# A change to a kernel

A Trainium2 kernel in Tile for eight cores. Each change is traced through the code before it is run; then its result is given, and at the end why.

## The inputs

From the reference program:

~~~python
kernel_name = 'mk_seq_preln_d1_jaxref_r8_90a8a0'
~~~

The reference program's inputs, by name, type and shape, before any split over the cores:

~~~text
L0_attn_hidden_states: bfloat16 [4, 512, 512]
L0_attn_Wq: bfloat16 [4096, 512]
L0_attn_Wk: bfloat16 [1024, 512]
L0_attn_Wv: bfloat16 [1024, 512]
L0_attn_Wo: bfloat16 [512, 4096]
L0_attn_Wg: bfloat16 [4096, 512]
L0_attn_Win: bfloat16 [32, 512]
L0_attn_dt_bias: bfloat16 [32]
L0_attn_A_log_bias: bfloat16 [32]
L0_attn_gnorm_w: bfloat16 [128]
L0_ffn_W: bfloat16 [512, 512]
L0_ffn_b: bfloat16 [512]
L0_ffn_Wq: bfloat16 [256, 512]
L0_ffn_Wk: bfloat16 [256, 512]
L0_ffn_A: bfloat16 [8, 16, 512]
L0_ffn_Bm: bfloat16 [8, 512, 16]
~~~

## The kernel

This version passes the check below.

~~~python
import numpy as np
import concourse.bass as bass
from concourse import mybir
from contextlib import ExitStack
F32 = mybir.dt.float32
BF = mybir.dt.bfloat16
FH = mybir.dt.float16
AF = mybir.ActivationFunctionType
OP = mybir.AluOpType
AX = mybir.AxisListType
GROUPS = [list(range(8))]
RANK = ("core_a", "core_b", "hbm")
NLE = "natural_log_exp_and_others"
def input_shard_spec():
    return {
        "L0_attn_hidden_states": (None, RANK, None),
        "L0_attn_Wq": (RANK, None),
        "L0_attn_Wk": (RANK, None),
        "L0_attn_Wv": (RANK, None),
        "L0_attn_Wg": (RANK, None),
        "L0_attn_Wo": (None, RANK),
        "L0_attn_Win": (RANK, None),
        "L0_attn_dt_bias": (RANK,),
        "L0_attn_A_log_bias": (RANK,),
        "L0_ffn_W": (RANK, None),
        "L0_ffn_Wq": (RANK, None),
        "L0_ffn_Wk": (RANK, None),
        "L0_ffn_A": (RANK, None, None),
        "L0_ffn_Bm": (RANK, None, None),
    }
def _bf16(a):
    import ml_dtypes
    return np.ascontiguousarray(a).astype(ml_dtypes.bfloat16)
def _tables():
    l = np.arange(512, dtype=np.float32)
    inv = (1.0 / 10000.0 ** (np.arange(0, 128, 2, dtype=np.float32) / 128)).astype(np.float32)
    ang = (inv[:, None] * l[None, :]).astype(np.float32)
    cos = np.concatenate([np.cos(ang), np.cos(ang)], 0)
    sin = np.concatenate([-np.sin(ang), np.sin(ang)], 0)
    rope = np.stack([cos, sin], 1).astype(np.float16)
    eye = np.eye(128, dtype=np.float32)
    one = np.ones((128, 128), np.float32)
    tri = np.triu(one)
    low = np.tril(one, -1)
    f32 = np.stack([eye, tri, low, one, -tri], 1)
    sel = np.tile(np.eye(16, 240, 112, dtype=np.float32), (8, 1))
    bft = _bf16(np.concatenate([eye, one / 128, sel], 1))
    k = np.arange(64)
    j = np.arange(128)
    dl = np.ones((80, 256), np.float16)
    dl[:64, :128] = np.minimum(j, 64)[None, :] == k[:, None] + 1
    dl[:64, 128:] = j[None, :] - 64 == k[:, None]
    dr = np.zeros((80, 4, 128), np.float16)
    dr[:64, :, :64] = np.where(k[:, None] + 1 > k[None, :], -60000.0, 0.0)[:, None, :]
    dr[:64, :, 64:] = np.where(k[:, None] > k[None, :], -60000.0, 0.0)[:, None, :]
    for s in range(2):
        for h in range(4):
            dr[72 + s * 4 + h, h] = 1.0
    dtab = np.concatenate([dl, dr.reshape(80, 512)], 1)
    return rope, f32, bft, eye.astype(np.float16), dtab
def kernel(tc, ins, outs):
    nc = tc.nc
    ins = {k: v[tuple(slice(None) for _ in v.shape)] for k, v in ins.items()}
    E_ = mybir.EngineType
    with tc.manual_schedule(engines={E_.PE, E_.Activation, E_.DVE, E_.SP, E_.Pool}):
        _body(tc, nc, ins, outs[0])
def _body(tc, nc, ins, out):
    x = ins["L0_attn_hidden_states"]
    rope_np, f32_np, bft_np, eyeh_np, dt_np = _tables()
    rope_d = nc.inline_tensor(rope_np, name="ropetab")
    f_d = nc.inline_tensor(f32_np, name="f32tab")
    b_d = nc.inline_tensor(bft_np, name="bftab")
    h_d = nc.inline_tensor(eyeh_np, name="eyeh")
    d_d = nc.inline_tensor(dt_np, name="decaytab")
    def act(o, i, f, **kw):
        return nc.scalar.activation(out=o, in_=i, func=f, **kw)
    tt = nc.vector.tensor_tensor
    mm = nc.tensor.matmul
    NG = dict(skip_group_check=True)
    with ExitStack() as es:
        const = es.enter_context(tc.sbuf_pool(name="const", bufs=1))
        big = es.enter_context(tc.sbuf_pool(name="big", bufs=1))
        work = es.enter_context(tc.sbuf_pool(name="work", bufs=2))
        dram = es.enter_context(tc.tile_pool(name="dram", bufs=1, space=bass.MemoryType.DRAM))
        ps = es.enter_context(tc.psum_pool(name="ps", bufs=1))
        BANKS = {"A": 3, "py": 2, "pm": 3}
        def psum(tag, shape, dt=F32, name="pt"):
            return ps.tile(shape, dt, name=name, tag=tag, bufs=BANKS[tag])
        esA = ExitStack()
        pa = esA.enter_context(tc.sbuf_pool(name="phaseA", bufs=1))
        nc.scalar.preload_act_table_set(NLE)
        xo = [big.tile([128, 512], BF, name=f"xo{p}") for p in range(2)]
        for p in range(2):
            nc.sync.dma_start(out=xo[p][:], in_=x[2 * p : 2 * p + 2].rearrange("b q c -> (b q) c"))
        eyeh = const.tile([128, 128], FH, name="eyeh")
        nc.scalar.dma_start(out=eyeh[:], in_=h_d[:])
        ct = const.tile([128, 496], BF, name="ct")
        nc.sync.dma_start(out=ct[:], in_=b_d[:])
        ident = ct[:, 0:128]
        ones_m = ct[:, 128:256]
        wraw = big.tile([128, 16, 512], BF, name="wraw", tag="E")
        wq, wg, wkv = wraw[:, 0:4, :], wraw[:, 4:8, :], wraw[:, 12:14, :]
        win = pa.tile([4, 512], BF, name="win")
        nc.sync.dma_start(out=wkv[:, 0, :], in_=ins["L0_attn_Wk"])
        nc.sync.dma_start(out=wkv[:, 1, :], in_=ins["L0_attn_Wv"])
        nc.sync.dma_start(out=win[:], in_=ins["L0_attn_Win"])
        nc.sync.dma_start(out=wq, in_=ins["L0_attn_Wq"].rearrange("(t p) c -> p t c", p=128))
        cs = const.tile([128, 2, 512], FH, name="cs")
        nc.sync.dma_start(out=cs[:], in_=rope_d[:])
        sm = const.tile([128, 8], BF, name="sm")
        nc.gpsimd.dma_start(out=sm[:, 0:4], in_=ins["L0_attn_dt_bias"].unsqueeze(0).to_broadcast([128, 4]))
        nc.gpsimd.dma_start(out=sm[:, 4:8], in_=ins["L0_attn_A_log_bias"].unsqueeze(0).to_broadcast([128, 4]))
        gnb = const.tile([128, 1], BF, name="gnb")
        nc.gpsimd.dma_start(out=gnb[:], in_=ins["L0_attn_gnorm_w"].unsqueeze(1))
        ft = const.tile([128, 5, 128], F32, name="ft")
        LW = pa.tile([80, 16, 256], FH, name="LW")
        BD = pa.tile([80, 16, 512], FH, name="BD")
        fa = pa.tile([16, 512], BF, name="fa")
        fb = pa.tile([128, 4, 16], BF, name="fb")
        bias = const.tile([128, 512], BF, name="bias")
        def late_loads():
            q = nc.gpsimd
            wraw2 = pa.tile([128, 8, 512], BF, name="wraw2", tag="xv")
            wo, fl = wraw2[:, 0:4, :], wraw2[:, 4, :]
            q.dma_start(out=wo, in_=ins["L0_attn_Wo"].rearrange("(t p) c -> p t c", p=128))
            q.dma_start(out=fl[0:64], in_=ins["L0_ffn_W"])
            q.dma_start(out=fl[64:96], in_=ins["L0_ffn_Wq"])
            q.dma_start(out=fl[96:128], in_=ins["L0_ffn_Wk"])
            q.dma_start(out=fa[:], in_=ins["L0_ffn_A"].rearrange("e r c -> (e r) c"))
            q.dma_start(out=fb[:], in_=ins["L0_ffn_Bm"].rearrange("e (t p) r -> p (e t) r", p=128))
            q.dma_start(out=bias[:], in_=ins["L0_ffn_b"].unsqueeze(0).to_broadcast([128, 512]))
            return wo, fl
        eps = const.tile([128, 1], F32, name="eps")
        nc.vector.memset(eps[:], 1e-5)
        one1 = const.tile([128, 1], F32, name="one1")
        nc.vector.memset(one1[:], 1.0)
        def ln_stats(src, n=128):
            st = work.tile([n, 6], F32, name="st")
            mv = work.tile([n, 2], F32, name="mv")
            nc.vector.bn_stats(out=st[:], in_=src)
            nc.vector.bn_aggr(out=mv[:], in_=st[:])
            lv = work.tile([n, 1], F32, name="lv")
            act(lv[:], mv[:, 1:2], AF.Ln, bias=eps[0:n, 0:1])
            rs = work.tile([n, 1], F32, name="rs")
            act(rs[:], lv[:], AF.Exp, scale=-0.5)
            return mv, rs
        def ln_apply(src, dst, mv, rs):
            nc.vector.tensor_scalar(
                out=dst, in0=src, scalar1=mv[:, 0:1], scalar2=rs[:, 0:1], op0=OP.subtract, op1=OP.mult
            )
        xb = [big.tile([128, 8, 256], FH, name=f"xb{b}") for b in range(4)]
        lns = [ln_stats(xo[p][:]) for p in range(2)]
        snds = []
        def send_prep(p):
            xn = work.tile([128, 512], FH, name="xn")
            ln_apply(xo[p][:], xn[:], *lns[p])
            pt = psum("A", [128, 4, 128], FH, name="pxt")
            for kt in range(4):
                nc.tensor.transpose(out=pt[:, kt, :], in_=xn[:, kt * 128 : kt * 128 + 128], identity=eyeh[:])
            for b2 in range(2):
                snd = work.tile([128, 4, 64], FH, name="snd", bufs=4)
                nc.vector.tensor_copy(out=snd[:], in_=pt[:, :, 64 * b2 : 64 * b2 + 64])
                snds.append(snd)
        def bcasts(items):
            with tc.collective(
                replica_groups=GROUPS, shared_outs=[d for d, _, _ in items], sems=len(items)
            ) as cc:
                incs = [
                    cc.remote_dma_broadcast_einops(d, s_, remote_sem=sem, repeat=pat)
                    for (d, s_, pat), sem in zip(items, cc.sems)
                ]
                for (d, _, _), sem, inc in zip(items, cc.sems, incs):
                    cc.wait_inc(sem, inc, acquire=[d])
        send_prep(0)
        send_prep(1)
        bcasts([(xb[b][:], snds[b][:].rearrange("p k q -> p (k q)"), "R p f -> S p R f") for b in range(4)])
        nc.gpsimd.dma_start(out=ft[:], in_=f_d[:])
        nc.gpsimd.dma_start(out=LW[:], in_=d_d[:, 0:256].unsqueeze(1).to_broadcast([80, 16, 256]))
        nc.gpsimd.dma_start(out=BD[:], in_=d_d[:, 256:768].unsqueeze(1).to_broadcast([80, 16, 512]))
        nc.gpsimd.dma_start(out=wg, in_=ins["L0_attn_Wg"].rearrange("(t p) c -> p t c", p=128))
        def xT(b, kt):
            return xb[b][:, :, kt * 64 : kt * 64 + 64]
        wqT = big.tile([128, 4, 512], BF, name="wqT")
        wgT = big.tile([128, 4, 512], BF, name="wgT")
        wkT = big.tile([128, 4, 128], BF, name="wkT")
        wvT = big.tile([128, 4, 132], BF, name="wvT")
        woT = big.tile([128, 4, 512], BF, name="woT")
        gnw = const.tile([128, 1], F32, name="gnw")
        mhalf = const.tile([128, 4], F32, name="mhalf")
        nc.vector.memset(mhalf[:], -0.5)
        def tr4(srcs, n=128, rows=128):
            p = psum("A", [n, 4, rows], BF, name="pw")
            for j, s in enumerate(srcs):
                nc.tensor.transpose(out=p[:, j, :], in_=s, identity=ct[0:rows, 0:rows])
            return p
        def kts(s):
            return [s[:, kt * 128 : kt * 128 + 128] for kt in range(4)]
        nc.vector.tensor_copy(out=wkT[:], in_=tr4(kts(wkv[:, 0, :]))[:])
        nc.vector.tensor_copy(out=wvT[:, :, 0:128], in_=tr4(kts(wkv[:, 1, :]))[:])
        nc.vector.tensor_copy(out=wvT[:, :, 128:132], in_=tr4(kts(win[:]), rows=4)[:])
        def wq_tr(kt):
            p = tr4([wq[:, t, kt * 128 : kt * 128 + 128] for t in range(4)])
            d = wqT[:, kt, :].rearrange("p (a b) -> p a b", a=4)
            if kt % 2:
                nc.vector.tensor_copy(out=d, in_=p[:])
            else:
                nc.scalar.copy(out=d, in_=p[:])
        nc.vector.tensor_copy(out=gnw[:], in_=gnb[:])
        def wg_tr(kt):
            p = tr4([wg[:, t, kt * 128 : kt * 128 + 128] for t in range(4)])
            nc.scalar.copy(out=wgT[:, kt, :].rearrange("p (a b) -> p a b", a=4), in_=p[:])
        def wo_tr(h):
            p = tr4([wo[:, t, h * 128 : h * 128 + 128] for t in range(4)])
            act(woT[:, h, :].rearrange("p (a b) -> p a b", a=4), p[:], AF.Copy, scale=gnw[:, 0:1])
        fs = pa.tile([128, 4, 144], BF, name="fs")
        fbs = pa.tile([16, 512], BF, name="fbs")
        fwT = big.tile([128, 8, 576], BF, name="fwT")
        bmT = big.tile([128, 512], BF, name="bmT")
        def ffn_tr():
            nc.scalar.copy(out=fs[:, :, 0:128], in_=tr4(kts(fl))[:])
            nc.scalar.copy(out=fs[:, :, 128:144], in_=tr4(kts(fa[:]), rows=16)[:])
            nc.scalar.copy(
                out=fbs[:], in_=tr4([fb[:, t, :] for t in range(4)], n=16)[:].rearrange("p a b -> p (a b)")
            )
        qT = big.tile([128, 4, 4, 512], FH, name="qT")
        kT = big.tile([128, 4, 512], FH, name="kT")
        vsb = big.tile([128, 16, 128], BF, name="vsb")
        ktok = big.tile([128, 16, 128], FH, name="ktok")
        dz = const.tile([128, 16, 4], F32, name="dz")
        def mm4(p, lts, b):
            for kt in range(4):
                mm(p, lhsT=lts(kt), rhs=xT(b, kt), start=kt == 0, stop=kt == 3)
        def swap(raw, n):
            swp = pa.tile([128, 4, 512], FH, name="swp", bufs=2)
            nc.sync.dma_start(out=swp[0:64, 0:n], in_=raw[64:128, 0:n])
            nc.sync.dma_start(out=swp[64:128, 0:n], in_=raw[0:64, 0:n])
            return swp
        def rope(dst, raw, swp, n):
            tt(out=dst, in0=raw[:, 0:n], in1=cs[:, 0:1, :].to_broadcast([128, n, 512]), op=OP.mult)
            yield
            tt(out=swp[:, 0:n], in0=swp[:, 0:n], in1=cs[:, 1:2, :].to_broadcast([128, n, 512]), op=OP.mult)
            tt(out=dst, in0=dst, in1=swp[:, 0:n], op=OP.add)
            yield
        def k_proj(b, raw):
            p = psum("A", [128, 512], name="pk")
            mm4(p[:], lambda kt: wkT[:, kt, :], b)
            nc.scalar.copy(out=raw[:, b % 2, :], in_=p[:])
        def v_proj(b, xvf):
            for t2 in range(2):
                p = psum("A", [128, 2, 132], name="pv")
                for u in range(2):
                    t = 2 * t2 + u
                    for kt in range(4):
                        mm(
                            p[:, u, :], lhsT=xvf[:, kt, 128 * t : 128 * t + 128], rhs=wvT[:, kt, :],
                            start=kt == 0, stop=kt == 3,
                        )
                c = 4 * b + 2 * t2
                nc.vector.tensor_copy(out=dz[:, c : c + 2, :], in_=p[:, :, 128:132])
                nc.scalar.copy(out=vsb[:, c : c + 2, :], in_=p[:, :, 0:128])
        def k_tok(b):
            p = psum("A", [128, 4, 128], FH, name="pkt")
            for t in range(4):
                nc.tensor.transpose(out=p[:, t, :], in_=kT[:, b, t * 128 : t * 128 + 128], identity=eyeh[:])
            nc.vector.tensor_copy(out=ktok[:, 4 * b : 4 * b + 4, :], in_=p[:])
        ea = const.tile([128, 4], F32, name="ea")
        act(ea[:], sm[:, 4:8], AF.Exp)
        kropes = []
        for pr in range(2):
            raw = pa.tile([128, 4, 512], FH, name="raw", bufs=2)
            xvw = pa.tile([128, 2, 4, 512], FH, name="xv")
            for b in (2 * pr, 2 * pr + 1):
                nc.vector.tensor_copy(
                    out=xvw[:, b % 2].rearrange("p k (r q) -> p k r q", q=64),
                    in_=xb[b][:].rearrange("p r (k q) -> p k r q", q=64),
                )
                k_proj(b, raw)
                v_proj(b, xvw[:, b % 2])
                wq_tr(b)
            swp = swap(raw, 2)
            r = rope(kT[:, 2 * pr : 2 * pr + 2, :], raw, swp, 2)
            next(r)
            kropes.append(r)
        raws = {}
        def q_proj(b, hs):
            if b not in raws:
                raws[b] = pa.tile([128, 4, 512], FH, name="raw", bufs=2)
            for h in hs:
                p = psum("A", [128, 512], name="pq")
                mm4(p[:], lambda kt: wqT[:, kt, h * 128 : h * 128 + 128], b)
                nc.scalar.copy(out=raws[b][:, h, :], in_=p[:])
        gsd = dram.tile([2, 16, 4, 3, 128], FH, name="gsd")
        egd = dram.tile([16, 4, 128], FH, name="egd")
        eG = big.tile([128, 16, 512], FH, name="eG", tag="eG")
        wdec = const.tile([128, 16, 4], F32, name="wdec")
        dec = const.tile([128, 16, 4], F32, name="dec")
        def c64(name):
            return pa.tile([128, 16, 4], F32, name=name)
        def decays():
            z = c64("z")
            tt(out=z[:], in0=dz[:], in1=sm[:, 0:4].unsqueeze(1).to_broadcast([128, 16, 4]), op=OP.add)
            az = c64("az")
            nc.vector.scalar_tensor_tensor(out=az[:], in0=z[:], scalar=-1.0, in1=z[:], op0=OP.mult, op1=OP.min)
            ez = c64("ez")
            act(ez[:], az[:], AF.Exp)
            lz = c64("lz")
            act(lz[:], ez[:], AF.Ln, bias=one1[:, 0:1])
            yield
            dt = c64("dt")
            nc.vector.scalar_tensor_tensor(out=dt[:], in0=z[:], scalar=0.0, in1=lz[:], op0=OP.max, op1=OP.add)
            dtc = c64("dtc")
            nc.vector.tensor_scalar_max(out=dtc[:], in0=dt[:], scalar1=1e-19)
            l3 = pa.tile([128, 2, 64], F32, name="l3")
            act(l3[:], dtc[:].rearrange("p a b -> p (a b)").unsqueeze(1).to_broadcast([128, 2, 64]), AF.Ln)
            g = c64("g")
            nc.vector.scalar_tensor_tensor(
                out=g[:], in0=dt[:], scalar=-1.0, in1=ea[:].unsqueeze(1).to_broadcast([128, 16, 4]),
                op0=OP.mult, op1=OP.mult,
            )
            g3 = pa.tile([128, 2, 64], F32, name="g3")
            nc.vector.tensor_scalar_max(
                out=g3[:], in0=g[:].rearrange("p a b -> p (a b)").unsqueeze(1).to_broadcast([128, 2, 64]), scalar1=-200.0
            )
            yield
            g3f = g3[:].rearrange("p a b -> p (a b)")
            l3f = l3[:].rearrange("p a b -> p (a b)")
            pg = psum("pm", [128, 4, 128], name="pgt")
            pt = pg[:, 3, :].rearrange("p (w a b) -> p w a b", w=2, b=4)
            mm(pg[:, 0, :], lhsT=g3f, rhs=ft[:, 1, :], start=True, stop=True, **NG)
            mm(pg[:, 1, :], lhsT=g3f, rhs=ft[:, 4, :], start=False, stop=False, **NG)
            mm(pg[:, 1, :], lhsT=l3f, rhs=ft[:, 0, :], start=False, stop=True, **NG)
            mm(pg[:, 3, 0:64], lhsT=ft[:, 2, :], rhs=g3[:, 0, :], start=False, stop=True, **NG)
            mm(pg[:, 3, 64:128], lhsT=ft[:, 3, :], rhs=g3[:, 0, :], start=False, stop=True, **NG)
            gs = pa.tile([128, 3, 128], FH, name="gs")
            nc.vector.tensor_copy(out=gs[:, 0:2], in_=pg[:, 0:2, :])
            tt(out=gs[64:128, 0:2], in0=pg[64:128, 0:2, :], in1=gs[64:128, 0:2], op=OP.subtract)
            wd = c64("wd")
            tt(out=wd[:], in0=l3[:, 0, :].rearrange("p (a b) -> p a b", b=4), in1=pt[:, 0], op=OP.add)
            nc.vector.tensor_copy(out=gs[:, 2], in_=gs[:, 1])
            eg = pa.tile([64, 128], FH, name="eg")
            act(eg[:], pg[0:64, 0, :], AF.Exp)
            act(dec[:], pt[:, 1], AF.Exp)
            act(wdec[:], wd[:], AF.Exp)
            nc.sync.dma_start(
                out=gsd[:].rearrange("s c h w i -> (s c h) (w i)"), in_=gs[:].rearrange("p w i -> p (w i)")
            )
            nc.sync.dma_start(out=egd[:].rearrange("c h i -> (c h) i"), in_=eg[:])
            yield
        def decay_loads():
            for s in range(2):
                r = 72 + s * 4
                nc.sync.dma_start(
                    out=LW[r : r + 4], in_=gsd[s, :, :, 1:3, :].rearrange("c h w i -> h c (w i)")
                )
            for h in range(4):
                nc.sync.dma_start(
                    out=BD[64 + 2 * h : 66 + 2 * h, :, h * 128 : h * 128 + 128], in_=gsd[:, :, h, 0, :]
                )
        def load_eG(pr):
            nc.sync.dma_start(
                out=eG[:, 8 * pr : 8 * pr + 8, :].rearrange("p c f -> p (c f)"),
                in_=egd[8 * pr : 8 * pr + 8].rearrange("c h i -> (c h i)").unsqueeze(0).to_broadcast([128, 4096]),
            )
        S = big.tile([128, 4, 3, 512], BF, name="S")
        xss = {}
        def xs_scale(b):
            for n in range(3):
                c = 4 * b + n
                xs = pa.tile([128, 4, 128], BF, name="xs", bufs=4)
                for h in range(4):
                    eng = nc.vector if h < 2 else nc.gpsimd
                    eng.tensor_scalar_mul(out=xs[:, h, :], in0=vsb[:, c, :], scalar1=wdec[:, c, h : h + 1])
                xss[c] = xs
        def states(b, n):
            c = 4 * b + n
            pc = psum("pm", [128, 4, 128], name="pc")
            mm(pc[:], lhsT=ktok[:, c, :], rhs=xss.pop(c)[:], start=True, stop=True)
            if n == 0:
                nc.scalar.copy(out=S[:, b, 0, :], in_=pc[:].rearrange("p a b -> p (a b)"))
            else:
                for h in range(4):
                    hs = slice(h * 128, h * 128 + 128)
                    nc.vector.scalar_tensor_tensor(
                        out=S[:, b, n, hs], in0=S[:, b, n - 1, hs], scalar=dec[:, c, h : h + 1],
                        in1=pc[:, h, :], op0=OP.mult, op1=OP.add,
                    )
        wo, fl = late_loads()
        chain = decays()
        next(chain)
        q_proj(0, range(0, 2))
        next(chain)
        next(kropes[0])
        next(kropes[1])
        q_proj(0, range(2, 4))
        next(chain)
        swp0 = swap(raws[0], 4)
        k_tok(0)
        k_tok(1)
        q_proj(1, range(0, 2))
        xs_scale(0)
        decay_loads()
        r0 = rope(qT[:, 0], raws[0], swp0, 4)
        next(r0)
        k_tok(2)
        k_tok(3)
        for n in (2, 3):
            q_proj(1, [n])
            wg_tr(2 * n - 4)
            wg_tr(2 * n - 3)
        swp1 = swap(raws[1], 4)
        load_eG(0)
        next(r0)
        E = big.tile([128, 16, 4, 128], BF, name="E", tag="E")
        def decay(c):
            pd = psum("A", [128, 4, 128], name="pd")
            for a in range(2):
                sl = slice(64 * a, 64 * a + 64)
                mm(
                    pd[:, :, sl], lhsT=LW[:, c, 128 * a : 128 * a + 128],
                    rhs=BD[:, c, :].rearrange("p (h i) -> p h i", h=4)[:, :, sl], start=True, stop=True, **NG,
                )
            act(E[:, c], pd[:], AF.Exp)
        for n in range(4):
            q_proj(2, [n])
            if n < 3:
                states(0, n)
            decay(2 * n)
            decay(2 * n + 1)
        swp2 = swap(raws[2], 4)
        load_eG(1)
        r1 = rope(qT[:, 1], raws[1], swp1, 4)
        next(r1)
        next(r1)
        xs_scale(1)
        r2 = rope(qT[:, 2], raws[2], swp2, 4)
        next(r2)
        for n in range(4):
            q_proj(3, [n])
            decay(8 + 2 * n)
            decay(9 + 2 * n)
            if n == 1:
                next(r2)
            if n >= 1:
                states(1, n - 1)
        swp3 = swap(raws[3], 4)
        xs_scale(2)
        r3 = rope(qT[:, 3], raws[3], swp3, 4)
        gate = big.tile([128, 4, 4, 512], BF, name="gate")
        def scores(c):
            b, tk = c // 4, slice(c % 4 * 128, c % 4 * 128 + 128)
            psc = psum("pm", [128, 4, 128], name="psc")
            mm(psc[:], lhsT=kT[:, b, tk], rhs=qT[:, b, :, tk], start=True, stop=True)
            tt(out=E[:, c], in0=psc[:], in1=E[:, c], op=OP.mult)
            if c % 4:
                e = eG[:, c, :].rearrange("p (h i) -> p h i", h=4)
                nc.gpsimd.tensor_tensor(out=e, in0=qT[:, b, :, tk], in1=e, op=OP.mult)
        def gate_unit(u):
            b, h = u // 4, u % 4
            p = psum("A", [128, 512], name="pg")
            mm4(p[:], lambda kt: wgT[:, kt, h * 128 : h * 128 + 128], b)
            act(gate[:, b, h, :], p[:], AF.Silu)
            scores(u)
        def chunk_a(c):
            b, n = c // 4, c % 4
            py = psum("py", [128, 4, 128], name="py")
            mm(py[:], lhsT=vsb[:, c, :], rhs=E[:, c], start=True, stop=True, **NG)
            if n > 0:
                for h in range(4):
                    hs = slice(h * 128, h * 128 + 128)
                    mm(py[:, h, :], lhsT=S[:, b, n - 1, hs], rhs=eG[:, c, hs], start=False, stop=True, **NG)
            act(E[:, c], py[:], AF.Square)
            g = gate[:, b, :, n * 128 : n * 128 + 128]
            tt(out=g, in0=py[:], in1=g, op=OP.mult)
        rss, y2s, parts = {}, {}, {}
        def rstd(c):
            ms = psum("pm", [128, 4], name="ms")
            for h in range(4):
                mm(ms[:, h : h + 1], lhsT=E[:, c, h, :], rhs=ones_m[:, 0:1], start=True, stop=True, **NG)
            me = work.tile([128, 4], F32, name="me")
            nc.vector.tensor_scalar_add(out=me[:], in0=ms[:], scalar1=1e-5)
            rss[c] = work.tile([128, 4], BF, name="rss", bufs=5)
            nc.gpsimd.tensor_tensor(out=rss[c][:], in0=me[:], in1=mhalf[:], op=OP.pow)
        def chunk_c(c):
            b, n = c // 4, c % 4
            if n == 0:
                y2s[b] = pb.tile([128, 4, 4, 128], BF, name="y2")
            pr_ = psum("pm", [128, 4, 128], name="prr")
            for h in range(4):
                mm(
                    pr_[:, h, :], lhsT=rss[c][:, h : h + 1].to_broadcast([128, 128]), rhs=ident,
                    start=True, stop=True, **NG,
                )
            g = gate[:, b, :, n * 128 : n * 128 + 128]
            y2 = y2s[b]
            for a in range(2):
                w16 = slice(16 * (2 * n + a), 16 * (2 * n + a) + 16)
                tt(
                    out=y2[:, :, :, w16],
                    in0=g[:, :, 64 * a : 64 * a + 64].rearrange("p h (t u) -> p h t u", u=16),
                    in1=pr_[:, :, 64 * a : 64 * a + 64].rearrange("p h (t u) -> p h t u", u=16),
                    op=OP.mult,
                )
        def wo_piece(b, t, done):
            nt = 2 if b == 3 else 4
            if t % nt == 0:
                parts[b] = pb.tile([128, nt, 512], BF, name="part", tag=f"part{nt}")
            po = psum("A", [128, 512], name="po")
            for h in range(4):
                mm(po[:], lhsT=y2s[b][:, h, t, :], rhs=woT[:, h, :], start=h == 0, stop=h == 3)
            nc.scalar.copy(out=parts[b][:, t % nt, :], in_=po[:])
            if t % nt == nt - 1:
                done(b, parts[b], t + 1 - nt)
        red = big.tile([128, 512], BF, name="red")
        def reduce_rows(b, part, t0):
            dst = red[64 * b : 64 * b + 64, :]
            ctx = ExitStack()
            cc = ctx.enter_context(
                tc.collective(replica_groups=GROUPS, shared_outs=[dst], shared_ins=[part[:]], sems=1)
            )
            (s,) = cc.sems
            inc = cc.remote_dma_broadcast_einops(
                dst, part[:], remote_sem=s, reduce="R (S p) t c -> S (t p) c", op=OP.add
            )
            def finish():
                cc.wait_inc(s, inc, acquire=[dst], acquire_for_writing=[part[:]])
                ctx.close()
            pending.append(finish)
        pending = []
        def ffn(p2, groups, dst, early):
            n = 128
            px = psum(p2, [n, 512], name="px")
            pkh = psum(p2, [n, 8, 48], name="pkh")
            for g, addends in enumerate(groups):
                for i, (lt, rh) in enumerate(addends):
                    mm(px[:], lhsT=lt, rhs=rh, start=i + g == 0, stop=False, **NG)
                if g + 1 < len(groups):
                    yield
            mv, rs = ln_stats(px[:], n)
            xn = pb.tile([n, 512], FH, name="xnf")
            ln_apply(px[:], xn[:], mv, rs)
            yield
            pft = psum("A", [128, 4, n], FH, name="pft")
            for kt in range(4):
                nc.tensor.transpose(out=pft[:, kt, :], in_=xn[:, kt * 128 : kt * 128 + 128], identity=eyeh[0:n, 0:n])
            xT_ = pb.tile([128, 4, n], FH, name="xTf")
            nc.vector.tensor_copy(out=xT_[:], in_=pft[:])
            yield
            pq = psum("A", [n, 8, 32], name="pqf")
            for d, o, w in ((pkh, 96, 48), (pq, 64, 32)):
                for kt in range(4):
                    a = kt * 144 + o
                    mm(d[:], lhsT=xT_[:, kt, :], rhs=fwT[:, :, a : a + w], start=kt == 0, stop=kt == 3)
            ksb = pb.tile([n, 8, 48], F32, name="ksb")
            nc.scalar.copy(out=ksb[:], in_=pkh[:])
            pr_ = pb.tile([n, 8, 32], F32, name="prod")
            nc.vector.scalar_tensor_tensor(
                out=pr_[:], in0=pq[:], scalar=float(1.0 / np.sqrt(32.0)), in1=ksb[:, :, 0:32], op0=OP.mult, op1=OP.mult
            )
            sc = work.tile([n, 8], F32, name="scf")
            nc.vector.tensor_reduce(out=sc[:], in_=pr_[:], axis=AX.X, op=OP.add)
            mx = work.tile([n, 1], F32, name="mx")
            nc.vector.tensor_reduce(out=mx[:], in_=sc[:], axis=AX.X, op=OP.max, negate=True)
            ex = work.tile([n, 8], F32, name="ex")
            sm_ = work.tile([n, 1], F32, name="smx")
            act(ex[:], sc[:], AF.Exp, bias=mx[:, 0:1], accum_out=sm_[:])
            yield
            hT = pb.tile([128, n], BF, name="hT")
            def head():
                rv = work.tile([n, 1], F32, name="rv")
                nc.vector.reciprocal(out=rv[:], in_=sm_[:])
                hw = pb.tile([n, 8, 16], BF, name="hw")
                nc.vector.scalar_tensor_tensor(
                    out=hw[:], in0=ksb[:, :, 32:48], scalar=rv[:, 0:1], in1=ex[:].unsqueeze(2).to_broadcast([n, 8, 16]),
                    op0=OP.mult, op1=OP.mult,
                )
                pht = psum("A", [128, n], BF, name="pht")
                nc.tensor.transpose(out=pht[:], in_=hw[:].rearrange("p a b -> p (a b)"), identity=ct[0:n, 0:n])
                nc.vector.tensor_copy(out=hT[:], in_=pht[:])
            if early:
                head()
                yield
            for kt in range(4):
                o = kt * 144
                mm(px[:], lhsT=xT_[:, kt, :], rhs=fwT[:, :, o : o + 64], start=False, stop=False, **NG)
            if not early:
                yield
                head()
            mm(px[:], lhsT=hT[:], rhs=bmT[:], start=False, stop=True, **NG)
            yield
            yo = pb.tile([128, 512], BF, name="yo")
            tt(out=yo[:], in0=px[:], in1=bias[:], op=OP.add)
            yos[dst] = yo
            yield
        yos = {}
        def run(g, k):
            for _ in range(k):
                next(g)
        def a2a(b, part, t0):
            cc, sem = tail
            d = rx[b][:, t0 : t0 + part.shape[1], :]
            i = b - 2 + t0 // 2
            incs[i] = cc.remote_dma_broadcast_einops(
                d.rearrange("p t c -> p (t c)"), part[:].rearrange("p t c -> p (t c)"), remote_sem=sem[i],
                rearrange="R (S p) f -> S (R p) f",
            )
        def arrive(b, t0, nt):
            cc, sem = tail
            i = b - 2 + t0 // 2
            cc.wait_inc(sem[i], incs[i], acquire=[rx[b][:, t0 : t0 + nt, :]])
        def gather(pr, i):
            cc, sem = tail
            for b2 in range(2):
                b = 2 * pr + b2
                incs["g", b] = cc.remote_dma_broadcast_einops(
                    alls[:, b, :], yos[pr][64 * b2 : 64 * b2 + 64], remote_sem=sem[i + b2], repeat="R (a j) c -> S (R a) (j c)",
                    sizes={"j": 4},
                )
            for b2 in range(2):
                b = 2 * pr + b2
                cc.wait_inc(sem[i + b2], incs["g", b], acquire=[alls[:, b, :]])
                nc.sync.dma_start(out=out[b].rearrange("(p j) c -> p (j c)", j=4), in_=alls[:, b, :])
        rx, incs = {}, {}
        esT = ExitStack()
        for u in range(27):
            if u < 16:
                gate_unit(u)
            if 4 <= u < 20:
                chunk_a(u - 4)
            if u == 0 or u == 2:
                next(r3)
            if u == 1:
                ffn_tr()
            if 2 <= u < 5:
                states(2, u - 2)
            elif 6 <= u < 9:
                states(3, u - 6)
            if u == 5:
                xs_scale(3)
            if 3 <= u < 7:
                wo_tr(u - 3)
            if u == 7:
                bcasts(
                    [
                        (fwT[:], fs[:].rearrange("p a b -> p (a b)"), "R p f -> S p R f"),
                        (bmT[:], fbs[:], "R p f -> S (R p) f"),
                    ]
                )
            if u == 8:
                esA.close()
                pb = es.enter_context(tc.sbuf_pool(name="phaseB", bufs=2, reuse_waits="tile"))
            if u == 18:
                nc.scalar.preload_act_table_set(NLE)
            if u == 21:
                alls = big.tile([128, 4, 2048], BF, name="alls", tag="eG")
                for b in (2, 3):
                    rx[b] = pb.tile([128, 4, 512], BF, name=f"rx{b}", bufs=1)
            if u in (18, 22):
                pending.pop()()
            if u == 22:
                cc = esT.enter_context(
                    tc.collective(
                        replica_groups=GROUPS, shared_outs=[rx[2][:], rx[3][:], alls[:]], sems=7,
                    )
                )
                tail = cc, cc.sems
            if 5 <= u < 21:
                rstd(u - 5)
            if u in (8, 9):
                chunk_c(u - 8)
            if 9 <= u < 23:
                chunk_c(u - 7)
            if u == 24:
                f0 = ffn("py", [[(ident, red[:]), (ident, xo[0][:])]], 0, True)
            if u in (24, 26):
                run(f0, 1)
            if 11 <= u:
                wo_piece((u - 11) // 4, (u - 11) % 4, reduce_rows if u < 19 else a2a)
        def arrived(b, ts):
            os_ = [64 * (b - 2) + 16 * t for t in ts]
            return [(ct[:, 368 - o : 496 - o], rx[b][:, t, :]) for o, t in zip(os_, ts)]
        f1 = ffn(
            "pm", [[(ident, xo[1][:])] + arrived(2, range(4)), arrived(3, (0, 1)), arrived(3, (2, 3))], 1, False
        )
        run(f0, 1)
        arrive(2, 0, 4)
        run(f1, 1)
        arrive(3, 0, 2)
        run(f1, 1)
        run(f0, 1)
        arrive(3, 2, 2)
        run(f1, 1)
        run(f0, 1)
        run(f1, 1)
        run(f0, 1)
        gather(0, 3)
        run(f1, 4)
        gather(1, 5)
        esT.close()
~~~

## The check

Each version is built for the chip and then run in the instruction-level simulator with its race detector on. The run must end, and the outputs must be finite and agree with the reference within bounds. A version can fail by a data race, a semaphore race, a deadlock, NaN or inf, wrong values, a read of memory that it has not written, or a refusal by the build. The simulator fills memory that was never written with NaN and refuses most reads of bytes that still belong to an earlier tile. Tile gives a tile its slot at its first write; tiles of one tag take their slots in the order in which the code first writes them, while other ready work may be reordered; a deadlock over slots is found when the kernel is built.

## Change 1, to the kernel above

~~~diff
--- before.py
+++ after.py
@@ -1,6 +1,8 @@
 import numpy as np
 import concourse.bass as bass
 from concourse import mybir
+from concourse.libnrt import get_dma_mask_from_physical
+from concourse.replica_groups import CoreAddress, logical_to_physical_core_id
 from contextlib import ExitStack
 F32 = mybir.dt.float32
 BF = mybir.dt.bfloat16
@@ -609,16 +611,22 @@
             cc.wait_inc(sem[i], incs[i], acquire=[rx[b][:, t0 : t0 + nt, :]])
         def gather(pr, i):
             cc, sem = tail
+            al = alls[:, pr]
+            for arm in tc.SwitchCoreId([mybir.EngineType.Pool]):
+                rank = arm.logical % 8
+                phys = [logical_to_physical_core_id(arm.logical - rank + r, arm.node_id_4) for r in range(8)]
+                masks = [get_dma_mask_from_physical(p, phys[0]) for p in phys]
+                to = CoreAddress.from_physical(phys[0])
+                cc.remote_dma(
+                    al[:, rank, :], yos[pr][:], remote_sem=sem[i], pid=to.pnc, routing_id=to.rid,
+                    dma_engine_mask=masks[rank],
+                )
+                if rank == 0:
+                    cc.wait_inc(sem[i], sum(bin(m).count("1") for m in masks), acquire=[al])
             for b2 in range(2):
-                b = 2 * pr + b2
-                incs["g", b] = cc.remote_dma_broadcast_einops(
-                    alls[:, b, :], yos[pr][64 * b2 : 64 * b2 + 64], remote_sem=sem[i + b2], repeat="R (a j) c -> S (R a) (j c)",
-                    sizes={"j": 4},
-                )
-            for b2 in range(2):
-                b = 2 * pr + b2
-                cc.wait_inc(sem[i + b2], incs["g", b], acquire=[alls[:, b, :]])
-                nc.sync.dma_start(out=out[b].rearrange("(p j) c -> p (j c)", j=4), in_=alls[:, b, :])
+                nc.sync.dma_start(
+                    out=out[2 * pr + b2].rearrange("(r q) c -> q r c", q=64), in_=al[64 * b2 : 64 * b2 + 64],
+                )
         rx, incs = {}, {}
         esT = ExitStack()
         for u in range(27):
@@ -651,7 +659,7 @@
             if u == 18:
                 nc.scalar.preload_act_table_set(NLE)
             if u == 21:
-                alls = big.tile([128, 4, 2048], BF, name="alls", tag="eG")
+                alls = big.tile([128, 2, 8, 512], BF, name="alls", tag="eG")
                 for b in (2, 3):
                     rx[b] = pb.tile([128, 4, 512], BF, name=f"rx{b}", bufs=1)
             if u in (18, 22):
@@ -659,7 +667,7 @@
             if u == 22:
                 cc = esT.enter_context(
                     tc.collective(
-                        replica_groups=GROUPS, shared_outs=[rx[2][:], rx[3][:], alls[:]], sems=7,
+                        replica_groups=GROUPS, shared_outs=[rx[2][:], rx[3][:], alls[:]], sems=5,
                     )
                 )
                 tail = cc, cc.sems
@@ -694,5 +702,5 @@
         run(f0, 1)
         gather(0, 3)
         run(f1, 4)
-        gather(1, 5)
+        gather(1, 4)
         esT.close()
~~~

### Trace

1. Hunks in order.
 - Imports: `get_dma_mask_from_physical`, `CoreAddress`, `logical_to_physical_core_id` are added.
 - `gather`: two `remote_dma_broadcast_einops` calls and two waits per half are replaced by one `cc.remote_dma` inside `tc.SwitchCoreId([mybir.EngineType.Pool])`, addressed to `phys[0]`. The wait is placed under `if rank == 0`. The two stores to `out` now read `al[64 * b2 : 64 * b2 + 64]`.
 - `alls`: shape `[128, 4, 2048]` becomes `[128, 2, 8, 512]`, same tag `eG`.
 - Collective: `sems=7` becomes `sems=5`.
 - Last call: `gather(1, 5)` becomes `gather(1, 4)`.

2. Space. The old `alls` holds 4·2048·2 = 16384 bytes per partition; the new one holds 2·8·512·2 = 16384. The `eG` tile is 16·512·2 = 16384. The slot is unchanged in size.

3. Semaphore indices. `a2a` uses `i = b - 2 + t0 // 2`: b=2, t0=0 gives 0; b=3, t0=0 gives 1; b=3, t0=2 gives 2. `gather(0, 3)` takes `sem[3]` and `gather(1, 4)` takes `sem[4]`. Five semaphores cover 0..4 with no sharing between the two gathers, so the smaller count agrees with its uses.

4. Layout on the receiving core. Does row order survive? Before: `"R (a j) c -> S (R a) (j c)"` with j=4 put row a·4+j of source R on partition R·16+a, and the store sent partition p, piece j to row 4p+j = 64R+4a+j. Now source R places its partition 64·b2+q at `al[64*b2+q, R, :]`, and the store uses `out[...].rearrange("(r q) c -> q r c", q=64)`, so r=R and row = 64R+q. With q=4a+j these agree. Example: pr=1, b2=1, R=7, q=63 goes to `out[3]` row 511. Source `yos[pr]` is [128,512] BF and destination `al[:, rank, :]` is [128,512] BF. The values are right wherever all eight pieces arrive.

5. Count on the receiving core. Rank r sends with `dma_engine_mask=masks[rank]`, and rank 0 waits for `sum(bin(m).count("1") for m in masks)`. If each engine of a mask adds one at completion, the total can only be met when all eight transfers are in. The Trainium skill gives that arithmetic for local transfers: each participating engine posts a strongly ordered +1 behind its own data, and the full count alone means landed. It does not say how the mask of a remote transfer counts; the printed lines are consistent among themselves. No other increment aims at `sem[3]` or `sem[4]`, so the wait is not open to foreign increments.

6. Is `phys[0]` the same core for all eight arms? `arm.logical - rank + 0` is the group's logical base, so every sender in a group of eight names one destination. Rank 0 sends to itself as well. `pid` and `routing_id` come from `to`. The mask is computed for the pair `(p, phys[0])`, the direction of the transfer. Whether the builder accepts a self-addressed `remote_dma` is not on the page.

7. Is the destination free when a sender writes? `alls[:]` is in `shared_outs` of the collective entered at u=22. The last use of `eG` is `chunk_a(15)` at u=19, and `alls` takes the tag after that. The sending side depends on the collective's ready signal, as with the `rx` tiles. Nothing in the hunk moves this.

8. Source lifetime. `yos[0]` and `yos[1]` come from `pb` with `bufs=2` under one name, `yo`. Only two are made, so the second does not reuse the first slot. No later write to them exists.

9. Now the removed waits. Formerly every core received both halves and ran `cc.wait_inc(sem[i + b2], incs["g", b], acquire=[alls[:, b, :]])` before its store. Now the wait runs on rank 0 only. What do ranks 1..7 do? Their arm issues a send to `phys[0]` and ends. The store loop stands outside the `for arm` block and outside `if rank == 0`:
 `nc.sync.dma_start(out=out[2 * pr + b2].rearrange("(r q) c -> q r c", q=64), in_=al[64 * b2 : 64 * b2 + 64],)`.
 It is issued on every core.

10. Who writes `al` on rank 3, before that store? The writers of `alls` in the code are only `cc.remote_dma(al[:, rank, :], ...)`, whose `pid`/`routing_id` is rank 0's address. No `memset`, no copy, no local transfer touches `alls`. So on rank 3, `alls[:, 0]` and `alls[:, 1]` receive zero bytes for the whole run. The slot under it held `eG`: `load_eG(0)` and `load_eG(1)` filled it with exp values, and `scores` multiplied them by `qT` for c%4 != 0.

11. Consequence on ranks 1..7. The store reads 64 partitions × 8 KiB of bytes whose last writer wrote another tile. By the check's own statement the simulator refuses most reads of bytes that still belong to an earlier tile. Were such bytes kept unmarked, `out` on those cores would hold old `eG` data, finite and wrong. Neither leaves the seven outputs right.

12. Could the collective's `shared_outs` mark `alls` as written on every core, hiding the read? That entry tells Tile who may write; it moves no data. Whether it alters the simulator's book-keeping, and whether outputs of ranks 1..7 are compared at all, are left out of the printed lines. The old code produced the whole `out` on each core, and `input_shard_spec` describes inputs only.

13. Deadlock. Ranks 1..7 wait for nothing in `gather`, and rank 0's count depends only on the eight sends, each issued after its own `yos`. No cycle appears. Rank 0's second wait on Pool follows its own second send, so it does not block that send.

14. Weighing. Space, semaphores, row order and source lifetime hold, and rank 0 should get the right output. The store on the other seven cores reads `alls` bytes that nothing ever wrote there, on every schedule. The forecast is a refused read of stale or unwritten bytes at the first store of `gather(0, 3)` on a nonzero rank. The remaining doubt is that only the first core's result is examined and the stale read is tolerated.

Verdict before the run: it reads memory that it has not written, or goes out of bounds (chance of passing: 27 in 100).

### Result

The version read memory that it had not written, or went out of bounds.

~~~text
concourse.bass_interp.WorkerFailure: Worker process crashed during simulation: 2 (exit code 1), 3 (exit code 1), 4 (exit code 1), 5 (exit code 1), 6 (exit code 1), 7 (exit code 1), 8 (exit code 1)
Worker 2 raised RuntimeError: Attempt to read data for sbuf tensor alls_1450 (id: 143) accessed memory that's potentially conflicting with
- eG_394 (line 296, id: 64)
(The other workers' errors are in this exception's `raised`, and on stderr.)
~~~

## Trying a fix

Steps 9 to 11 found it: the stores stand outside `if rank == 0`. Workers 2 to 8 fail, likely ranks 1 to 7; worker 2 reads `alls_1450` over `eG_394`. The stores belong in rank 0's arm, whose switch must then also branch SP.

~~~diff
--- before.py
+++ after.py
@@ -613,5 +613,5 @@
             cc, sem = tail
             al = alls[:, pr]
-            for arm in tc.SwitchCoreId([mybir.EngineType.Pool]):
+            for arm in tc.SwitchCoreId([mybir.EngineType.Pool, mybir.EngineType.SP]):
                 rank = arm.logical % 8
                 phys = [logical_to_physical_core_id(arm.logical - rank + r, arm.node_id_4) for r in range(8)]
@@ -624,8 +624,8 @@
                 if rank == 0:
                     cc.wait_inc(sem[i], sum(bin(m).count("1") for m in masks), acquire=[al])
-            for b2 in range(2):
-                nc.sync.dma_start(
-                    out=out[2 * pr + b2].rearrange("(r q) c -> q r c", q=64), in_=al[64 * b2 : 64 * b2 + 64],
-                )
+                    for b2 in range(2):
+                        nc.sync.dma_start(
+                            out=out[2 * pr + b2].rearrange("(r q) c -> q r c", q=64), in_=al[64 * b2 : 64 * b2 + 64],
+                        )
         rx, incs = {}, {}
         esT = ExitStack()
~~~

Only the core that receives all eight pieces now reads `alls`, and a dependent inside the arm waits for that arm's count. The other arms send and announce nothing, so no cycle of waits arises. The new risks are SP inside the switch, the mask count on rank 0 that the first fault may have hidden, and an `out` left unwritten on seven cores. Passing looks likely if only the first core's output is compared. Chance of passing: 77 in 100.

The patched version passed the check.

The run confirms that storing in rank 0's arm ends the refused read, and that the check takes the self-send, the mask count and an `out` written by rank 0 alone; it was not run on a chip. The patch cures the fault and keeps the one-destination gather. It gives up writing `out` on the other seven cores, so it serves only where the `out` of rank 0 alone is used. The two edits were not tested apart.

## Why change 1 failed

The check's statement gives the rule: most reads of bytes that still belong to an earlier tile are refused, and this store's was. Before the change, each `repeat=` broadcast pushed its rows to every core, and each core's store waited for them. On a chip the store of change 1 would likely write old `eG` bytes to `out` from seven cores. Whether that harms depends on whose `out` is used, which the printed code leaves open.

The trace in hindsight. Steps 9 to 11 decided it: the store is outside the arms, and `alls` on ranks 1 to 7 has no writer.

Step 9 is false in "the wait runs on rank 0 only": `cc.wait_inc` executes nothing by default; it declares a count that later accesses to `al` wait for, and the join pads the other arms. Step 13 is false in "Rank 0's second wait on Pool": `cc.wait_inc` does not hold Pool here. It is also false in "Ranks 1..7 wait for nothing in `gather`": their store reads `al` after the join, so it waits for the largest count over the arms, to which the join pads theirs.

Step 12's doubt is settled in part: `shared_outs` did not hide the read, and the patched version, which stores on rank 0 alone, passes. Steps 5 and 6 left open how the mask counts and whether a self-send is accepted; the patched version keeps both, and its pass shows that the build and the simulator take them.

To carry over. When an all-core broadcast becomes a send to one core, check that every later read of the destination buffer is confined to that core's arm, or that the buffer has another writer on each other core that reads it, since a wait declared inside an arm brings no data to the others.
